# A change to a kernel

A Trainium2 kernel in raw Bass. Each change is traced through the code before it is run; then its result is given, and at the end why.

## The inputs

From the reference program:

~~~python
kernel_name = 'mk_decoder_preln_d1_seqx_r8_6490e1'
~~~

The reference program's inputs, by name, type and shape:

~~~text
x: float32 [16, 128, 256]
ctx_512: float32 [16, 128, 64]
L0_attn_Wr: float32 [256, 256]
L0_attn_br: float32 [256]
L0_attn_Wk: float32 [256, 256]
L0_attn_bk: float32 [256]
L0_attn_Wv: float32 [256, 256]
L0_attn_bv: float32 [256]
L0_attn_Wg: float32 [256, 256]
L0_attn_bg: float32 [256]
L0_attn_Wo: float32 [256, 256]
L0_attn_bo: float32 [256]
L0_attn_ln_g: float32 [256]
L0_attn_ln_b: float32 [256]
L0_attn_maa_k: float32 [256]
L0_attn_maa_v: float32 [256]
L0_attn_maa_r: float32 [256]
L0_attn_maa_g: float32 [256]
L0_attn_time_decay: float32 [32]
L0_attn_time_faaaa: float32 [32]
L0_xattn_Wq: float32 [256, 256]
L0_xattn_Wkv_expand: float32 [512, 64]
L0_xattn_Wout: float32 [256, 256]
L0_ffn_router_w: float32 [8, 256]
L0_ffn_w_gate: float32 [8, 256, 176]
L0_ffn_w_up: float32 [8, 256, 176]
L0_ffn_w_down: float32 [8, 176, 256]
L0_ffn_sw_gate: float32 [256, 704]
L0_ffn_sw_up: float32 [256, 704]
L0_ffn_sw_down: float32 [704, 256]
L0_ffn_shared_gate_w: float32 [256]
~~~

## The kernel

This version passes the check below. Parts that the changes do not touch are left out, as marked.

~~~python
from contextlib import ExitStack
import concourse.bass as bass
from concourse import mybir
F32 = mybir.dt.float32
F32R = mybir.dt.float32r
BF16 = mybir.dt.bfloat16
I32 = mybir.dt.int32
ALU = mybir.AluOpType
ACT = mybir.ActivationFunctionType
AX = mybir.AxisListType.X
P = 128
NEG = -1.0e30
def decoder_layer(nc, x, ctx_in, Wr, br, Wk, bk, Wv, bv, Wg, bg, Wo, bo, ln_g, ln_b,
                  maa_k, maa_v, maa_r, maa_g, time_decay, time_faaaa, Wq, Wkv, Wout,
                  router_w, w_gate, w_up, w_down, sw_gate, sw_up, sw_down, shared_gate_w, out):
    B, T, C = x.shape
    H = time_decay.shape[0]
    N = C // H
    L = ctx_in.shape[2]
    XH = 16
    XD = C // XH
    E, _, I = w_gate.shape
    SI = sw_gate.shape[1]
    KC = C // P
    GB = 4
    NG = B // GB
    GT = GB * T
    HT = GT // 2
    NR = E * I
    NF = NR + SI
    FB = -(-NF // P)
    FP = FB * P
# ... lines 33 to 38 left out
    with es:
# ... lines 40 to 45 left out
        def sem(name):
            return es.enter_context(nc.semaphore(name))
        ident = sb("ident", [P, P], F32)
        identb = sb("identb", [P, P], BF16)
        wA = sb("wA", [P, 4, KC, C], F32)
        wO = sb("wO", [P, KC, C], F32)
        wX = sb("wX", [P, 2, KC, C], F32)
# ... lines 53 to 55 left out
        wGl, rawG = sb_with_view("wGl", "rawG", [P, KC, FP])
        wUl, rawU = sb_with_view("wUl", "rawU", [P, KC, FP])
        wDl, rawD = sb_with_view("wDl", "rawD", [P, FB, C])
        wDh, rawS = sb_with_view("wDh", "rawS", [P, FB, C])
        wRh = sb("wRh", [P, KC, E + 2], F32R)
        wRl = sb("wRl", [P, KC, E + 2], F32R)
        maskS = sb("maskS", [P, P], BF16)
        selc = sb("selc", [P, XH], BF16)
        onesp = sb("onesp", [P, 2, 2 * XD], F32)
        decay = sb("decay", [P, H, P], F32)
        bvB = sb("bvB", [P, C], F32)
        boB = sb("boB", [P, C], F32)
        cols = sb("cols", [P, 9, KC], F32)
        BR, BK, BG, LNG, LNB, MR, MK, MV, MG = range(9)
        mhalf = sb("mhalf", [P, GB], F32)
        rev = sb("rev", [P, E], F32)
        headvar = sb("headvar", [P, KC, H], F32)
        headsel = sb("headsel", [P, KC, P], F32)
        mcol = sb("mcol", [P, 4], F32)
        xcol = sb("xcol", [P, 2], F32)
        xTf, pexB = sb_with_view("xTf", "pexB", [P, 2, KC, GT])
# ... lines 77 to 89 left out
        A = sb("A", [P, 10240], F32)
# ... lines 91 to 96 left out
        VW = 4 * N
        vpad = A[:, 4096:5120].rearrange("p (s n) -> p s n", s=2)
# ... lines 99 to 105 left out
        xvp = A[:, R2 + 2048:R2 + 4096].rearrange("p (b h n) -> p b h n", b=GB, h=XH)
# ... lines 107 to 115 left out
        xT1 = A[:, 1024:2048].rearrange("p (k n) -> p k n", k=KC)
        qT = A[:, 5120:6144].rearrange("p (m t) -> p m t", m=KC)
# ... lines 118 to 123 stand in the diff
            return pex2 if g == 0 and b % 2 else pex
        def attend_bank(g, b):
            return score_base(g, b) if g == 0 else 4
        tok2 = A[:, 5120:6144].rearrange("p (b c) -> p b c", b=GB)
        S = sb("S", [P, 400], F32)
# ... lines 129 to 132 left out
        lg = small(GB, E + 2)
# ... lines 134 to 140 left out
        td = S[:, 320:320 + H]
        tf = S[:, 352:352 + H]
        dist = A[:, R2 + 3656:R2 + 3656 + P]
        v_mean = A[:, R2 + 3784:R2 + 3784 + KC * H].rearrange("p (k h) -> p k h", k=KC)
        v_sum = A[:, R2 + 3848:R2 + 3848 + KC * H].rearrange("p (k h) -> p k h", k=KC)
        b_mean = A[:, R2 + 3912:R2 + 3912 + H]
        cwD = nc.dram_tensor("cw_rows", (NG, E + 1, GT), F32, kind="Internal").ap()
        PSB = es.enter_context(nc.psum_tensor("bank", [P, 8, 512], F32))
        PS = [PSB[:, i, :] for i in range(8)]
        row_in = sem("row_in")
        decay_in = sem("decay_in")
        edge_in = sem("edge_in")
        bias_in = sem("bias_in")
        w_in = [sem(f"w_in{n}") for n in range(9)]
        f_in = sem("f_in")
        ident_made = sem("ident_made")
        consts = sem("consts")
        pads = sem("pads")
        rw_zero = sem("rw_zero")
        w_tp = sem("w_tp")
        w_taken = sem("w_taken")
        v_centred = sem("v_centred")
        router_lo = sem("router_lo")
        head_step = sem("head_step")
        mask_cols = sem("mask_cols")
# ... lines 166 to 175 stand in the diff
        xres_in = sem("xres_in")
        ctx_arrived = sem("ctx_arrived")
# ... lines 178 to 197 left out
        y_part = sem("y_part")
# ... lines 199 to 209 left out
        xvp_zero = sem("xvp_zero")
# ... lines 211 to 250 left out
        x3_ready = sem("x3_ready")
        out_done = sem("out_done")
# ... lines 253 to 268 stand in the diff
            return n + 1 if n < W_V else n
        wd = w_down.rearrange("e i h -> (e i) h")
        RB = NR // P
        SB = SI // P
        FW = [(wGh, wGl, rawG, 0), (wGh, wGl, rawG, 1), (wUh, wUl, rawU, 0), (wUh, wUl, rawU, 1)]
        FD = [(0, 6), (6, RB), (RB, RB + SB)]
        NFW = len(FW) + len(FD) + 1
        def split_part(n, pool_side):
            if n < 4:
                hi, lo, raw, k = FW[n]
                w = slice(FCUT, NF) if pool_side else slice(0, FCUT)
                return hi[:, k, w], lo[:, k, w], raw[:, k, w]
            if n < 7:
                j0, j1 = FD[n - 4]
                cut = j0 + 2 * (j1 - j0) // 3
                w = slice(cut, j1) if pool_side else slice(j0, cut)
                return wDh[:, w, :], wDl[:, w, :], rawD[:, w, :]
            return wDh[0:64, FB - 1, :], wDl[0:64, FB - 1, :], rawD[0:64, FB - 1, :]
        FCUT = 2 * NF // 3
        def split_hi(n):
            if n < 4:
                hi, lo, raw, k = FW[n]
                return hi[:, k, 0:NF], raw[:, k, 0:NF]
            if n < 7:
                j0, j1 = FD[n - 4]
                return wDh[:, j0:j1, :], rawD[:, j0:j1, :]
            return wDh[0:64, FB - 1, :], rawD[0:64, FB - 1, :]
        F_LANDED = [32, 64, 96, 128, 144, 160, 176, 192]
        def expert_rows(j):
            cuts = sorted({j * P, min((j + 1) * P, NF)} | {n * I for n in range(1, E + 1) if j * P < n * I < (j + 1) * P})
            return [(a - j * P, b - j * P, min(a // I, E)) for a, b in zip(cuts, cuts[1:])]
        def cw_bank(g):
            return 6 if g + 1 < NG else 1
        CW_DMAS = [len(expert_rows(n % FB)) for n in range(FN)]
# ... lines 303 to 305 left out
        POINTS = ["n0", "n1", "n2", "n3", "n4", "n5"] + [f"x{b}{p}" for b in range(GB) for p in "abc"] + ["y0", "r0", "r1"]
        COUNT = dict(n0=1, n1=2, n2=3, n3=2, n4=2, n5=2, y0=1, r0=3, r1=1)
# ... lines 308 to 310 left out
        LAST = dict(COUNT, n2=2, n5=1, r0=5)
        assert sum(COUNT.values()) == sum(LAST.values()) == TICKS
        def ticks_at(g, point):
# ... lines 314 to 323 stand in the diff
            sp.dma_start(td, time_decay.partition_broadcast(P)).then_inc(decay_in, 16)
            for n, v in ((MR, maa_r), (MK, maa_k), (MV, maa_v), (MG, maa_g), (BR, br), (BK, bk), (BG, bg)):
                with nc.allow_non_contiguous_dma(reason="256 values"):
# ... lines 327 to 341 stand in the diff
                for k in range(KC):
                    ks = slice(k * P, (k + 1) * P)
                    sp.dma_start(raw[:, k, 0:NR].rearrange("p (e i) -> p e i", e=E), we[:, ks, :].rearrange("e p i -> p e i")).then_inc(f_in, 16)
                    sp.dma_start(raw[:, k, NR:NF], ws[ks, :]).then_inc(f_in, 16)
            for (j0, j1), src in zip(FD, (wd, wd, sw_down)):
                s0 = (j0 - (RB if j0 >= RB else 0)) * P
                sp.dma_start(rawD[:, j0:j1, :], src[s0:s0 + (j1 - j0) * P, :].rearrange("(j p) c -> p j c", p=P)).then_inc(f_in, 16)
            sp.dma_start(rawD[0:64, FB - 1, :], sw_down[SB * P:SI, :]).then_inc(f_in, 16)
            def ffn_tick(f, n):
                c = f * FN + n
                if n < FN:
                    if c >= CWS:
                        sp.wait_ge(h_scaled, c - CWS + 1)
                    for a, b, e in expert_rows(n % FB):
                        hs = slice((n // FB) * HT, (n // FB + 1) * HT)
                        sp.dma_start(cwb[a:b, c % CWS, :], cwD[f, e, hs].partition_broadcast(b - a)).then_inc(cwb_in[c % CWS], 16)
                for half, when in ((0, FB + 8), (1, TICKS - 1)):
                    if n == when:
                        sp.wait_ge(x3_ready, f * 2 + half + 1)
                        bs = slice(f * GB + 2 * half, f * GB + 2 * half + 2)
                        sp.dma_start(out[bs].rearrange("b t c -> t b c"), res[:, f % 2, 2 * half:2 * half + 2, :]).then_inc(out_done, 16)
            def point(g, name):
                if g:
                    for n in ticks_at(g, name):
                        ffn_tick(g - 1, n)
# ... lines 367 to 391 left out
        def _(pool):
            done = [0]
            def made(ins):
                done[0] += 1
                ins.then_inc(consts, 1)
                pool.wait_ge(consts, done[0])
            made(pool.memset(ident[:], 0.0))
            made(pool.affine_select(out=ident[:], in_=ident[:], compare_op=ALU.not_equal, fill=1.0, base=0,
                                    pattern=[[-1, P]], channel_multiplier=1))
            pool.sem_inc(ident_made, 1)
            pool.iota(dist, pattern=[[1, P]], base=-1, channel_multiplier=-1,
                      allow_small_or_imprecise_dtypes=True).then_inc(dist_made, 1)
            pool.wait_ge(dist_made, 1)
            pool.tensor_scalar(dist, dist, 0.0, None, ALU.max).then_inc(dist_made, 1)
            made(pool.memset(mhalf[:], -0.5))
            made(pool.memset(headvar[:], 1.0 / N))
# ... lines 408 to 414 stand in the diff
                pool.tensor_scalar(ve[:, i, :], mv[:, i, :, 1], LN_EPS, None, ALU.add).then_inc(ln_var[s], 1)
                pool.wait_ge(ln_var[s], g + 1)
                pool.tensor_tensor(rstd[:, i, :], ve[:, i, :], mhalf[:], ALU.pow).then_inc(ln_rstd[s], 1)
            layer_rstd(0, 0)
            def zero_edge(g):
                if g:
# ... lines 421 to 431 stand in the diff
                    pool.wait_ge(r_ready, g * 2 + m + 1)
                if u == 0:
                    pool.wait_ge(mask_cols, 1)
                    if g:
                        pool.wait_ge(xn_turned[2], g * 4)
                if u >= 2:
# ... lines 438 to 474 stand in the diff
                    pool.wait_ge(h_hi, c + 1)
                    pool.tensor_tensor(hT[:, c % 2, 1, :], hb[:, c % 2, :], hT[:, c % 2, 0, :].bitcast(F32),
                                       ALU.subtract).then_inc(h_lo, 1)
                if n < FN:
                    c = f * FN + n
# ... lines 480 to 504 stand in the diff
                point(g, "n3")
                point(g, "n4")
                point(g, "n5")
                for b in range(GB):
# ... lines 509 to 512 left out
                    for i in range(4):
                        pool.wait_ge(p_exp, g * 16 + 4 * b + i + 1)
                        e3 = weights_of(g, b)[:, i, :].rearrange("p (h t) -> p h t", h=4)
                        pool.affine_select(out=e3, in_=e3, compare_op=ALU.is_ge, fill=0.0, base=0,
                                           pattern=[[0, 4], [1, T]], channel_multiplier=-1).then_inc(p_ready, 1)
# ... lines 518 to 526 left out
                if g + 1 < NG:
                    receptance(g + 1, 0)
                    receptance(g + 1, 1)
            for n in range(TICKS):
                ffn_tick(NG - 1, n)
# ... lines 532 to 539 stand in the diff
                act.wait_ge(w_tp, n + 1)
                act.activation(dst, PS[W_BANK[n]][:, :].rearrange("p (i o) -> p i o", i=KC), ACT.Copy).then_inc(w_taken, 1)
            take_weight(0, wA[:, 0])
            take_weight(1, wA[:, 1])
            take_weight(3, wA[:, 3])
            def mixed_input(g):
                act.wait_ge(xn_turned[0], g * 4 + 4)
                act.wait_ge(edge_zero, g + 1)
                act.activation(xnT[:, 0, :, 1:T + 1], PS[2][:, :].rearrange("p (b t) -> p b t", b=GB), ACT.Copy).then_inc(xnT_act, 1)
            def take_rk(g):
                if g == 0:
                    act.wait_ge(row_in, 16 * 8)
                for m in range(2):
                    act.wait_ge(proj_done, g * 8 + m + 1)
                    act.activation(rT[:, m, :], PS[4 if m == 0 else 2][:, :], ACT.Identity, bias=cols[:, BR, m:m + 1]).then_inc(r_ready, 1)
                for m in range(2):
                    act.wait_ge(proj_done, g * 8 + 2 + m + 1)
                    act.activation(kT[:, m, :], PS[3 + m][:, :], ACT.Identity, bias=cols[:, BK, m:m + 1]).then_inc(k_ready, 1)
            def take_g(g):
                for m in range(2):
                    act.wait_ge(proj_done, g * 8 + 6 + m + 1)
                    act.activation(gact[:, m, :], PS[4 if m == 0 else 2][:, :], ACT.Silu, bias=cols[:, BG, m:m + 1]).then_inc(g_ready, 1)
            def pad_v(g, u):
                half, b = u // 4, u % 4
# ... lines 564 to 570 stand in the diff
                               vt[:, b, half * P:(half + 1) * P].rearrange("p (h n) -> p h n", n=N), ACT.Copy).then_inc(vpad_ready, 1)
            def take_y(g, e):
                act.wait_ge(y_part, g * 8 + 2 * (e + 1))
                if e:
                    act.wait_ge(var_done, g * 4 + e)
                act.activation(y_part_of(e), PS[4][:, 0:QT], ACT.Copy).then_inc(y_copied, 1)
                act.activation(y_sq, PS[4][:, 0:QT], ACT.Square).then_inc(y_squared, 1)
            def ffn_tick(f, n):
                if 1 <= n <= FN:
# ... lines 580 to 583 left out
                    act.activation(hT[:, c % 2, 0, :], hb[:, c % 2, :], ACT.Copy).then_inc(h_hi, 1)
                if n < FN:
                    c = f * FN + n
                    act.wait_ge(gu_ready, c + 1)
# ... lines 588 to 618 stand in the diff
                for e in range(3):
# ... lines 620 to 625 stand in the diff
                point(g, "n0")
                act.wait_ge(kp_ready, g * 4 + 4)
                if g == 0:
                    act.wait_ge(mask_cols, 2)
                for m in range(2):
                    for w in range(2):
                        act.activation(kbd[:, m, w, :].rearrange("p (q e t) -> p e q t", q=2, e=2),
                                       PSB[:, 1:3, m * HT:(m + 1) * HT].rearrange("p e (q t) -> p e q t", q=2), ACT.Copy,
                                       scale=xcol[:, w:w + 1]).then_inc(kbd_ready, 1)
                point(g, "n1")
# ... lines 636 to 682 left out
                act.activation(r_e[:], r_z[:], ACT.Exp).then_inc(r_exp, 1)
                if g + 1 < NG:
                    take_g(g + 1)
                act.wait_ge(cw_turned, g + 1)
                act.activation(cwT, PS[cw_bank(g)][0:E + 1, :], ACT.Copy).then_inc(cwT_ready, 1)
# ... lines 688 to 690 left out
        def _(pe):
# ... lines 692 to 697 stand in the diff
                        last = nc.tensor.transpose(bank[:, o * P:(o + 1) * P], kv_raw[:, o].rearrange("p d l -> p (d l)"), ident[:])
                elif n == W_RT:
                    for k in range(KC):
                        last = nc.tensor.transpose(bank[:, k * (E + 2):(k + 1) * (E + 2)], rw_raw[:, k * P:(k + 1) * P],
                                                   ident[0:E + 2, 0:E + 2])
                else:
# ... lines 704 to 710 stand in the diff
                    pe.wait_ge(xn_ready[s], g * 4 + b + 1)
                    for k in range(KC):
                        last = nc.tensor.transpose(PS[bank + k][:, b * T:(b + 1) * T], src[:, b, k * P:(k + 1) * P], ident[:])
                    last.then_inc(xn_turned[s], 1)
            RING = [4, 2, 3]
            def project(g, i):
                for m in range(2):
# ... lines 718 to 727 left out
                    for k in range(KC):
                        c = 2 * i + k
                        pe.wait_ge(xm_ready, g * 8 + c + 1)
                        if i == 2:
                            for b in range(2):
                                t = slice((2 * m + b) * T, (2 * m + b + 1) * T)
                                last = mm(bank[:, b * C:(b + 1) * C], xm[:, c % 4, t], wA[:, i, k, :],
# ... lines 735 to 742 left out
            def gate_up(f, n):
# ... lines 744 to 750 left out
                for a, wh, wl in ((0, wGh, wGl), (HT, wUh, wUl)):
                    for k in range(KC):
                        last = three(PS[5 + c % 2][:, a:a + HT], wh[:, k, js], wl[:, k, js], xTf[:, 0, k, t], xTf[:, 1, k, t],
                                     k == 0, k == 1, True)
                last.then_inc(gu_ready, 1)
            def down(f, n):
# ... lines 757 to 760 left out
                hi, lo = hT[:, c % 2, 0, :], hT[:, c % 2, 1, :]
                for b in range(2):
# ... lines 763 to 766 left out
                    last = mm(o, lo[:, t], wDh[:, j, :], start=False, stop=j == FB - 1, skip_group_check=True)
# ... lines 768 to 773 left out
            def point(g, name):
                if g:
                    for n in ticks_at(g, name):
                        ffn_tick(g - 1, n)
            pe.wait_ge(ident_made, 1)
# ... lines 779 to 794 stand in the diff
                    if u == 0:
                        if g == 0:
                            pe.wait_ge(w_taken, taken_by_act(8))
# ... lines 798 to 920 left out
                def key_scores(b):
# ... lines 922 to 928 left out
                    for h in range(4):
                        for i in range(4):
                            rows = slice(32 * i, 32 * i + 32)
                            last = mm(PS[score_base(g, b) + i][:, h * T:(h + 1) * T], kbd[rows, h // 2, h % 2, t], qT[rows, h // 2, t], start=False, stop=True,
# ... lines 933 to 935 left out
                def attend(b):
                    pe.wait_ge(p_ready, g * 16 + 4 * b + 4)
                    if b and g:
                        pe.wait_ge(yT_ready, g * 4 + b)
                    for m in range(2):
                        for s in range(2):
                            for w in range(2):
                                for i in range(4):
                                    v = xvp[:, b, 8 * m + 2 * i + w, :] if s == 0 else onesp[:, w, :]
                                    a = (2 * s + m) * T
                                    last = mm(PS[attend_bank(g, b)][32 * i:32 * i + 32, a:a + T], v, weights_of(g, b)[:, i, (2 * m + w) * T:(2 * m + w + 1) * T],
                                              start=w == 0, stop=w == 1, skip_group_check=True)
                    last.then_inc(o_part, 1)
                if g == 0:
                    query_scores(0)
                    query_scores(1)
                    for b in (0, 2):
                        turn_maxima(b)
                        key_scores(b)
# ... lines 955 to 964 stand in the diff
                        query_scores(b)
# ... lines 966 to 970 left out
                        attend(b)
# ... lines 972 to 997 left out
                for b in range(GB):
                    last = nc.tensor.transpose(PS[cw_bank(g)][0:E + 1, b * T:(b + 1) * T], cw[:, b, :], ident[:])
# ... lines 1000 to 1007 left out
        def _(dve):
            tt, ts, stt = nc.vector.tensor_tensor, nc.vector.tensor_scalar, nc.vector.scalar_tensor_tensor
            def pair(bank):
                return bank[:, :].rearrange("p (b c) -> p b c", b=2)
            def layer_stats(s, g, src):
                i = 0 if s == 0 else 1
                for b in range(GB):
                    nc.vector.bn_stats(st[:, i, b, :], src[:, b, :]).then_inc(ln_stats[s], 1)
# ... lines 1016 to 1018 left out
            def layer_apply(s, g, src, dst):
                i = 0 if s == 0 else 1
                dve.wait_ge(ln_rstd[s], g + 1)
# ... lines 1022 to 1035 stand in the diff
                dve.wait_ge(edge_zero, g + 1)
                nc.vector.tensor_copy(xnT[:, 1, :, 1:T + 1], PS[3][:, :].rearrange("p (b t) -> p b t", b=GB)).then_inc(xnT_dve, 1)
                dve.wait_ge(xnT_act, g + 1)
                tt(XX[:, 0], xnT[:, 0, :, 0:T], xnT[:, 0, :, 1:T + 1], ALU.subtract).then_inc(xx_ready, 1)
                dve.wait_ge(xnT_dve, g + 1)
                tt(XX[:, 1], xnT[:, 1, :, 0:T], xnT[:, 1, :, 1:T + 1], ALU.subtract).then_inc(xx_ready, 1)
            def mixed_input(g, c):
                i, k = c // 2, c % 2
                if c < 2:
                    dve.wait_ge(xx_ready, g * 2 + c + 1)
                if c >= 4:
                    dve.wait_ge(proj_done, g * 8 + 2 * (i - 2) + 2)
                stt(xm[:, c % 4, :].rearrange("p (b t) -> p b t", b=GB), XX[:, k], cols[:, MR + i, k:k + 1],
                    xnT[:, k, :, 1:T + 1], ALU.mult, ALU.add).then_inc(xm_ready, 1)
            def take_v(g):
                for q in range(2):
                    dve.wait_ge(proj_done, g * 8 + 4 + q + 1)
# ... lines 1053 to 1102 stand in the diff
            def ffn_tick(f, n):
                if n - 3 in (FB - 1, FN - 1):
                    half = (n - 3) // FB
                    dve.wait_ge(down_done, f * FN + (half + 1) * FB)
                    r = res[:, f % 2, 2 * half:2 * half + 2, :]
                    tt(r, pair(PS[7]), r, ALU.add).then_inc(x3_ready, 1)
                if n < FN:
                    c = f * FN + n
                    dve.wait_ge(silu_done, c + 1)
                    tt(hb[:, c % 2, :], hb[:, c % 2, :], PS[5 + c % 2][:, HT:GT], ALU.mult).then_inc(gu_used, 1)
            def point(g, name):
# ... lines 1114 to 1130 stand in the diff
                    if u >= 2 and i == 0:
                        dve.wait_ge(y_part, g * 8 + u - 1)
                    tt(att[:, (u % 2) * 4 + i, :].rearrange("p (j t) -> p j t", j=4),
                       PS[SCORE_BANKS[(4 * u + i) % 7]][:, :].rearrange("p (j t) -> p j t", j=4),
                       decay[:, first:first + 4, :], ALU.mult).then_inc(pt_ready, 1)
# ... lines 1136 to 1143 stand in the diff
                        dve.wait_ge(s_ready, g * 32 + 32)
                        ins = ts(gn_var, PS[4][:, 2 * P:3 * P], GN_EPS, None, ALU.add)
                    else:
                        dve.wait_ge(gn_step, g * GN_STEPS + n)
                        n -= 1
                        if n == 0:
                            ins = tt(gn_var, PS[4][:, 3 * P:4 * P], gn_var, ALU.add)
                        elif n == 1:
                            ins = ts(gn_y.bitcast(I32), gn_var.bitcast(I32), 1, None, ALU.logical_shift_right)
# ... lines 1153 to 1208 left out
                def attended(b):
                    dve.wait_ge(o_part, g * 4 + b + 1)
                    if b:
                        dve.wait_ge(yT_ready, g * 4 + b)
                    nc.vector.reciprocal(rec, PS[attend_bank(g, b)][:, 2 * P:4 * P]).then_inc(rec_ready, 1)
                    dve.wait_ge(rec_ready, g * 4 + b + 1)
                    tt(yT[:, :, b * T:(b + 1) * T], PS[attend_bank(g, b)][:, 0:2 * P].rearrange("p (m t) -> p m t", m=KC),
                       rec.rearrange("p (m t) -> p m t", m=KC), ALU.mult).then_inc(yT_ready, 1)
                if g == 0:
                    maxima(0)
                    maxima(1)
                    dve.wait_ge(x_in, 16 * (g + 2))
# ... lines 1221 to 1233 stand in the diff
                    for b in range(GB):
                        maxima(b)
# ... lines 1236 to 1320 left out
~~~

## The check

Each version is built for the chip and then run in the instruction-level simulator with its race detector on. The run must end, and the outputs must be finite and agree with the reference within bounds. A version can fail by a data race, a semaphore race, a deadlock, NaN or inf, wrong values, a read of memory that it has not written, or a refusal by the build. The simulator fills memory that was never written with NaN and refuses most reads of bytes that still belong to an earlier tile.

## Change 1, to the kernel above

~~~diff
--- before.py
+++ after.py
@@ -118,6 +118,7 @@
         pex = A[:, 0:2048].rearrange("p (i n) -> p i n", i=4)
         yT = gact
         pex2 = pexB[:].rearrange("p z k n -> p (z k) n")
+        bonus = pexB[:].rearrange("p z k n -> p (z k n)").rearrange("p (h t) -> p h t", h=H // 2)
         def score_base(g, b):
             return 4 * (b % 2) if g == 0 else 0
         def weights_of(g, b):
@@ -166,10 +167,11 @@
         dist_made = sem("dist_made")
         td_exp = sem("td_exp")
         td_neg = sem("td_neg")
-        decay_arg = sem("decay_arg")
         decay_exp = sem("decay_exp")
         decay_cut = sem("decay_cut")
-        decay_ready = sem("decay_ready")
+        decay_low = sem("decay_low")
+        decay_high = sem("decay_high")
+        bonus_made = sem("bonus_made")
         f_hi = sem("f_hi")
         f_lo = [sem("f_lo_dve"), sem("f_lo_pool")]
         x_in = sem("x_in")
@@ -253,16 +255,17 @@
         R_EXP = 14
         R_STEPS = 20
         GN_STEPS = 13
-        CONSTS = 2 + 1 + 3 + 1 + 3 * GB + 2 + 2 + E + 9 + 3
+        HEADVAR_MADE = 2 + 1 + 3
+        CONSTS = HEADVAR_MADE + 1 + 3 * GB + 2 + 2 + E + 9 + 3
         block = es.enter_context(nc.Block())
-        sq = [Wr, Wk, Wv, Wg, None, Wo, Wq, Wout, None]
-        W_V, W_KV, W_RT = 2, 4, 8
+        sq = [Wr, Wk, Wv, Wg, Wo, Wq, Wout]
+        W_V, W_O, W_Q, W_OUT, W_KV, W_RT = 2, 4, 5, 6, 7, 8
         sq_raw = [rawS[:].rearrange("p j c -> p (j c)")[:, n * 512:(n + 1) * 512].rearrange("p (o i) -> p o i", o=KC) for n in range(7)]
-        raw_of = {0: 0, 1: 1, 2: 2, 3: 3, 5: 4, 6: 5, 7: 6}
         flatS = rawS[:].rearrange("p j c -> p (j c)")
         kv_raw = flatS[:, 3584:4096].rearrange("p (o d l) -> p o d l", o=4, d=2)
         rw_raw = flatS[0:E + 2, 4096:4096 + C]
-        W_BANK = [0, 1, 5, 6, 7, 0, 1, 5, 6]
+        W_BANK = [0, 1, 5, 6, 7, 0, 1, 6, 7]
+        W_SINCE = {W_Q: 0, W_OUT: 1, W_KV: 3, W_RT: W_O}
         W_EARLY = 4
         SCORE_BANKS = [0, 1, 2, 3, 5, 6, 7]
         def taken_by_act(n):
@@ -314,10 +317,9 @@
             count = LAST if g == NG - 1 else COUNT
             first = sum(count[p] for p in POINTS[:POINTS.index(point)])
             return range(first, first + count[point])
-        PIECES = ["n0", "n2", "n3", "n5", "x0a", "x0b", "x2a", "x2b"]
-        assert len(PIECES) == NFW
-        def piece_at(point):
-            return PIECES.index(point) if point in PIECES else None
+        HIGH_AT = dict(n1=(3, 4), n2=(5, 6, 7))
+        LOW_AT = dict(n2=(0,), n3=(1,), n5=(2, 3), x0a=(4, 5), x2a=(6, 7))
+        LOW_POOL_AT = dict(n5=(3,), x1c=(4,), x3c=(5, 6))
         @block.sync
         def _(sp):
             sp.dma_start(tokx, x[0:GB].rearrange("b t c -> t b c")).then_inc(x_in, 16)
@@ -327,15 +329,15 @@
                     sp.dma_start(cols[:, n, :], v.rearrange("(k p) -> p k", p=P)).then_inc(row_in, 16)
             sp.dma_start(tf, time_faaaa.partition_broadcast(P)).then_inc(row_in, 16)
             sp.dma_start(bvB[:], bv.partition_broadcast(P)).then_inc(bias_in, 16)
-            for n, v in ((LNG, ln_g), (LNB, ln_b)):
-                with nc.allow_non_contiguous_dma(reason="256 values"):
-                    sp.dma_start(cols[:, n, :], v.rearrange("(k p) -> p k", p=P)).then_inc(edge_in, 16)
-            sp.dma_start(boB[:], bo.partition_broadcast(P)).then_inc(edge_in, 16)
             for d in range(2):
                 sp.dma_start(kv_raw[:, :, d, :], Wkv.rearrange("(o p) l -> p o l", p=P)).then_inc(w_in[W_KV], 16)
             sp.wait_ge(rw_zero, 1)
             sp.dma_start(rw_raw[0:E, :], router_w).then_inc(w_in[W_RT], 16)
             sp.dma_start(rw_raw[E:E + 1, :], shared_gate_w.unsqueeze(0)).then_inc(w_in[W_RT], 16)
+            for n, v in ((LNG, ln_g), (LNB, ln_b)):
+                with nc.allow_non_contiguous_dma(reason="256 values"):
+                    sp.dma_start(cols[:, n, :], v.rearrange("(k p) -> p k", p=P)).then_inc(edge_in, 16)
+            sp.dma_start(boB[:], bo.partition_broadcast(P)).then_inc(edge_in, 16)
             for n in range(W_EARLY):
                 sp.wait_ge(w_in[n], 16)
             for raw, we, ws in ((rawG, w_gate, sw_gate), (rawU, w_up, sw_up)):
@@ -408,7 +410,20 @@
             for base, sign in ((0, 1), (N - 1, -1)):
                 made(pool.affine_select(out=headvar[:], in_=headvar[:], compare_op=ALU.is_ge, fill=0.0, base=base,
                                         pattern=[[sign * P, KC], [-sign * N, H]], channel_multiplier=sign))
-            headvar_made = done[0]
+            assert done[0] == HEADVAR_MADE, done[0]
+            made(pool.memset(vpad, 0.0))
+            VPAD_MADE = done[0]
+            made(pool.memset(identb[:], 0.0))
+            made(pool.affine_select(out=identb[:], in_=identb[:], compare_op=ALU.not_equal, fill=1.0, base=0,
+                                    pattern=[[-1, P]], channel_multiplier=1))
+            made(pool.memset(maskS[:], 0.0))
+            made(pool.affine_select(out=maskS[:], in_=maskS[:], compare_op=ALU.is_ge, fill=NEG, base=0,
+                                    pattern=[[-1, P]], channel_multiplier=1))
+            made(pool.memset(onesp[:], 0.0))
+            for w in range(2):
+                made(pool.memset(onesp[:, w, XD * w:XD * w + XD], 1.0))
+            for n in range(E):
+                made(pool.memset(rev[:, n:n + 1], float(E - n)))
             def layer_rstd(s, g):
                 i = 0 if s == 0 else 1
                 pool.wait_ge(ln_mean[s], g * 4 + 4)
@@ -421,11 +436,6 @@
                     pool.wait_ge(o_part, g * 4)
                 pool.memset(xnT[:, :, :, 0:1], 0.0).then_inc(edge_zero, 1)
             zero_edge(0)
-            made(pool.memset(vpad, 0.0))
-            for hs in (slice(0, H // 2), slice(H // 2, H)):
-                pool.wait_ge(decay_exp, 1 + hs.start // (H // 2))
-                pool.affine_select(out=decay[:, hs, :], in_=decay[:, hs, :], compare_op=ALU.is_gt, fill=0.0, base=0,
-                                   pattern=[[0, H // 2], [1, P]], channel_multiplier=-1).then_inc(decay_cut, 1)
             def receptance(g, u):
                 m, b = u // 4, u % 4
                 if b == 0:
@@ -438,37 +448,33 @@
                     pool.wait_ge(s_ready, g * 32 + 4 * (u - 1))
                 pool.tensor_tensor(rbd[:, u % 2, :, :], rT[:, m, b * T:(b + 1) * T].unsqueeze(1).to_broadcast([P, 4, T]),
                                    mcol[:].unsqueeze(2).to_broadcast([P, 4, T]), ALU.mult).then_inc(rbd_ready, 1)
-            receptance(0, 0)
-            receptance(0, 1)
             for b in range(GB):
                 rows = headsel[32 * b:32 * b + 32]
                 made(pool.memset(rows, 1.0))
                 for base, sign in ((0, 1), (N - 1, -1)):
                     made(pool.affine_select(out=rows, in_=rows, compare_op=ALU.is_ge, fill=0.0, base=base,
                                             pattern=[[sign * P, KC], [sign, P]], channel_multiplier=-sign * N))
-            made(pool.memset(identb[:], 0.0))
-            made(pool.affine_select(out=identb[:], in_=identb[:], compare_op=ALU.not_equal, fill=1.0, base=0,
-                                    pattern=[[-1, P]], channel_multiplier=1))
-            made(pool.memset(maskS[:], 0.0))
-            made(pool.affine_select(out=maskS[:], in_=maskS[:], compare_op=ALU.is_ge, fill=NEG, base=0,
-                                    pattern=[[-1, P]], channel_multiplier=1))
-            for n in range(E):
-                made(pool.memset(rev[:, n:n + 1], float(E - n)))
             made(pool.memset(selc[:], 0.0))
             for base in range(0, -P, -XH):
                 made(pool.affine_select(out=selc[:], in_=selc[:], compare_op=ALU.not_equal, fill=1.0, base=base,
                                         pattern=[[-1, XH]], channel_multiplier=1))
-            made(pool.memset(onesp[:], 0.0))
-            for w in range(2):
-                made(pool.memset(onesp[:, w, XD * w:XD * w + XD], 1.0))
             assert done[0] == CONSTS, done[0]
+            def decay_cut_half(n):
+                hs = slice(n * H // 2, (n + 1) * H // 2)
+                pool.wait_ge(decay_exp, n + 1)
+                pool.affine_select(out=decay[:, hs, :], in_=decay[:, hs, :], compare_op=ALU.is_gt, fill=0.0, base=0,
+                                   pattern=[[0, H // 2], [1, P]], channel_multiplier=-1).then_inc(decay_cut, 1)
+            def diagonal(n):
+                hs = slice(H // 2 + n * H // 4, H // 2 + (n + 1) * H // 4)
+                pool.tensor_tensor(decay[:, hs, :], decay[:, hs, :], bonus[:, n * H // 4:(n + 1) * H // 4, :], ALU.add).then_inc(decay_high, 1)
+            decay_cut_half(0)
+            receptance(0, 0)
+            receptance(0, 1)
+            decay_cut_half(1)
+            pool.wait_ge(decay_cut, 2)
+            pool.wait_ge(bonus_made, 2)
             for t in (wGh, wGl, wUh, wUl):
                 pool.memset(t[:, :, NF:FP].bitcast(F32), 0.0).then_inc(pads, 1)
-            pool.wait_ge(pads, 4)
-            pool.wait_ge(w_tp, 9)
-            for t in (wDh, wDl):
-                pool.memset(t[64:P, FB - 1, :].bitcast(F32), 0.0).then_inc(pads, 1)
-            pool.wait_ge(pads, 6)
             def ffn_tick(f, n):
                 if 1 <= n <= FN:
                     c = f * FN + n - 1
@@ -480,25 +486,38 @@
                     pool.wait_ge(gu_used, c + 1)
                     pool.wait_ge(cwb_in[c % CWS], cwb_landed(f, n))
                     pool.tensor_tensor(hb[:, c % 2, :], hb[:, c % 2, :], cwb[:, c % CWS, :], ALU.mult).then_inc(h_scaled, 1)
+            def split_low(n):
+                pool.wait_ge(f_hi, n + 1)
+                hi, lo, raw = split_part(n, True)
+                pool.tensor_tensor(lo, raw, hi.bitcast(F32), ALU.subtract).then_inc(f_lo[1], 1)
             def point(g, name):
                 if g:
                     for n in ticks_at(g, name):
                         ffn_tick(g - 1, n)
-                elif piece_at(name) is not None and piece_at(name) < NFW - 1:
-                    n = piece_at(name)
-                    pool.wait_ge(f_hi, n + 1)
-                    hi, lo, raw = split_part(n, True)
-                    pool.tensor_tensor(lo, raw, hi.bitcast(F32), ALU.subtract).then_inc(f_lo[1], 1)
+                else:
+                    for n in LOW_POOL_AT.get(name, ()):
+                        split_low(n)
             for g in range(NG):
                 for u in range(2, 8):
                     receptance(g, u)
-                pool.wait_ge(y_part, g * 8 + 8)
-                pool.memset(xvp, 0.0).then_inc(xvp_zero, 1)
-                point(g, "n0")
+                    if g == 0 and u == 2:
+                        diagonal(0)
+                    elif g == 0 and u == 3:
+                        diagonal(1)
+                    elif g == 0 and u >= 5:
+                        split_low(u - 5)
                 if g == 0:
                     pool.wait_ge(edge_in, 48)
                 pool.wait_ge(xres_in, g * 16 + 16)
                 pool.tensor_tensor(res[:, g % 2], res[:, g % 2], boB[:].unsqueeze(1).to_broadcast([P, GB, C]), ALU.add).then_inc(xbo_ready, 1)
+                pool.wait_ge(y_part, g * 8 + 8)
+                pool.memset(xvp, 0.0).then_inc(xvp_zero, 1)
+                if g == 0:
+                    pool.wait_ge(w_tp, 9)
+                    for t in (wDh, wDl):
+                        pool.memset(t[64:P, FB - 1, :].bitcast(F32), 0.0).then_inc(pads, 1)
+                    pool.wait_ge(pads, 6)
+                point(g, "n0")
                 point(g, "n1")
                 point(g, "n2")
                 layer_rstd(1, g)
@@ -532,8 +551,7 @@
         @block.scalar
         def _(act):
             for n, src in enumerate(sq):
-                if src is not None:
-                    act.dma_start(sq_raw[raw_of[n]], src.rearrange("(o p) i -> p o i", p=P)).then_inc(w_in[n], 16)
+                act.dma_start(sq_raw[n], src.rearrange("(o p) i -> p o i", p=P)).then_inc(w_in[n], 16)
             act.wait_ge(decay_in, 16)
             act.activation(td, td, ACT.Exp).then_inc(td_exp, 1)
             def take_weight(n, dst):
@@ -564,7 +582,7 @@
                 if u == 0:
                     act.wait_ge(v_ready, g * 2 + 2)
                     if g == 0:
-                        act.wait_ge(consts, 2 + 4 + 1)
+                        act.wait_ge(consts, HEADVAR_MADE + 1)
                 if u >= 2:
                     act.wait_ge(y_part, g * 8 + u - 1)
                 act.activation(vpad[:, u % 2, :].rearrange("p (h n) -> p h n", n=VW)[:, :, 0:N],
@@ -588,31 +606,46 @@
                     if c >= 2:
                         act.wait_ge(h_lo, c - 1)
                     act.activation(hb[:, c % 2, :], PS[5 + c % 2][:, 0:HT], ACT.Silu).then_inc(silu_done, 1)
+            def split_high(n):
+                act.wait_ge(f_in, F_LANDED[n])
+                if n == 4:
+                    act.wait_ge(w_tp, 9)
+                hi, raw = split_hi(n)
+                act.activation(hi, raw, ACT.Copy).then_inc(f_hi, 1)
             def point(g, name):
                 if g:
                     for n in ticks_at(g, name):
                         ffn_tick(g - 1, n)
-                elif piece_at(name) is not None:
-                    n = piece_at(name)
-                    act.wait_ge(f_in, F_LANDED[n])
-                    if n == 4:
-                        act.wait_ge(w_tp, 9)
-                    hi, raw = split_hi(n)
-                    act.activation(hi, raw, ACT.Copy).then_inc(f_hi, 1)
+                else:
+                    for n in HIGH_AT.get(name, ()):
+                        split_high(n)
+            def decay_powers(n):
+                if n == 0:
+                    act.wait_ge(td_neg, 1)
+                    act.wait_ge(dist_made, 2)
+                for h in range(n * H // 2, (n + 1) * H // 2):
+                    last = act.activation(decay[:, h, :], dist, ACT.Exp, scale=td[:, h:h + 1])
+                last.then_inc(decay_exp, 1)
+            def bonus_half(n):
+                if n == 0:
+                    act.wait_ge(row_in, 16 * 8)
+                for h in range(n * H // 4, (n + 1) * H // 4):
+                    last = act.activation(bonus[:, h, :], ident[:], ACT.Copy, scale=tf[:, H // 2 + h:H // 2 + h + 1])
+                last.then_inc(bonus_made, 1)
+            bonus_half(0)
             mixed_input(0)
-            for n in range(2):
-                act.wait_ge(decay_arg, n + 1)
-                hs = slice(n * H // 2, (n + 1) * H // 2)
-                act.activation(decay[:, hs, :], decay[:, hs, :], ACT.Exp).then_inc(decay_exp, 1)
+            take_weight(W_O, wO[:])
+            take_weight(W_Q, wX[:, 0])
+            take_weight(W_OUT, wX[:, 1])
+            decay_powers(0)
             take_rk(0)
-            take_g(0)
+            decay_powers(1)
+            bonus_half(1)
             act.wait_ge(w_tp, W_KV + 1)
             act.activation(wK[:], PS[W_BANK[W_KV]][:, :], ACT.Copy).then_inc(w_taken, 1)
-            take_weight(5, wO[:])
-            take_weight(6, wX[:, 0])
-            take_weight(7, wX[:, 1])
             act.wait_ge(w_tp, W_RT + 1)
             act.activation(wRh[:], PS[W_BANK[W_RT]][:, 0:KC * (E + 2)].rearrange("p (k e) -> p k e", k=KC), ACT.Copy).then_inc(w_taken, 1)
+            take_g(0)
             for g in range(NG):
                 pad_v(g, 0)
                 pad_v(g, 1)
@@ -620,6 +653,8 @@
                     pad_v(g, 2 * e + 2)
                     pad_v(g, 2 * e + 3)
                     take_y(g, e)
+                    if g == 0:
+                        split_high(e)
                 take_y(g, 3)
                 act.wait_ge(ctx_turned, g + 1)
                 act.activation(cT, PS[0][:, 0:HT], ACT.Copy).then_inc(cT_ready, 1)
@@ -692,6 +727,8 @@
             mm = nc.tensor.matmul
             def turn_weight(n):
                 pe.wait_ge(w_in[n], 32 if n in (W_KV, W_RT) else 16)
+                if n in W_SINCE:
+                    pe.wait_ge(w_taken, taken_by_act(W_SINCE[n]))
                 bank = PS[W_BANK[n]]
                 if n == W_KV:
                     for o in range(4):
@@ -704,7 +741,7 @@
                     for i in range(KC):
                         for o in range(KC):
                             last = nc.tensor.transpose(bank[:, i * C + o * P:i * C + (o + 1) * P],
-                                                       sq_raw[raw_of[n]][:, o, i * P:(i + 1) * P], ident[:])
+                                                       sq_raw[n][:, o, i * P:(i + 1) * P], ident[:])
                 last.then_inc(w_tp, 1)
             def turn_norm(s, g, src, bank):
                 for b in range(GB):
@@ -779,16 +816,15 @@
             for n in range(W_EARLY):
                 turn_weight(n)
             turn_norm(0, 0, tokx, 2)
-            pe.wait_ge(w_taken, taken_by_act(W_EARLY - 1))
+            for n in range(W_EARLY, W_KV):
+                turn_weight(n)
             project(0, 0)
             project(0, 1)
+            turn_weight(W_KV)
+            turn_weight(W_RT)
             pe.wait_ge(v_centred, 1)
             project(0, 2)
             project(0, 3)
-            for n in range(W_EARLY, 9):
-                if n == 8:
-                    pe.wait_ge(w_taken, 3)
-                turn_weight(n)
             for g in range(NG):
                 def scores(u):
                     m, t = u // 4, slice((u % 4) * T, (u % 4 + 1) * T)
@@ -955,10 +991,9 @@
                         turn_maxima(b + 1)
                         key_scores(b + 1)
                         attend(b)
+                        attend(b + 1)
                         if b == 0:
                             query_scores(2)
-                        attend(b + 1)
-                        if b == 0:
                             query_scores(3)
                 else:
                     for b in range(GB):
@@ -1022,14 +1057,16 @@
                 for b in range(GB):
                     ts(dst[:, b, :], src[:, b, :], mv[:, i, b, 0:1], rstd[:, i, b:b + 1], ALU.subtract, ALU.mult).then_inc(xn_ready[s], 1)
             nc.vector.memset(rw_raw, 0.0).then_inc(rw_zero, 1)
+            dve.wait_ge(consts, HEADVAR_MADE)
+            nc.vector.tensor_reduce(mcol[:], headvar[:, 0, 0:P // N].rearrange("p (q j) -> p j q", j=4), AX, ALU.add).then_inc(head_step, 1)
+            dve.wait_ge(head_step, 1)
+            ts(mcol[:], mcol[:], float(N), None, ALU.mult).then_inc(mask_cols, 1)
+            dve.wait_ge(mask_cols, 1)
+            nc.vector.tensor_reduce(xcol[:], mcol[:].rearrange("p (w j) -> p w j", w=2), AX, ALU.add).then_inc(mask_cols, 1)
             dve.wait_ge(td_exp, 1)
             ts(td, td, 1.0e30, -1.0, ALU.min, ALU.mult).then_inc(td_neg, 1)
             dve.wait_ge(x_in, 16)
             layer_stats(0, 0, tokx)
-            def decay_args(n):
-                hs = slice(n * H // 2, (n + 1) * H // 2)
-                tt(decay[:, hs, :], dist.unsqueeze(1).to_broadcast([P, H // 2, P]), td[:, hs].unsqueeze(2).to_broadcast([P, H // 2, P]),
-                   ALU.mult).then_inc(decay_arg, 1)
             layer_apply(0, 0, tokx, tokx)
             def input_differences(g):
                 dve.wait_ge(xn_turned[0], g * 4 + 4)
@@ -1053,50 +1090,38 @@
                     if q == 0:
                         dve.wait_ge(xm_ready, g * 8 + 8)
                         if g == 0:
-                            dve.wait_ge(head_step, 5)
+                            dve.wait_ge(head_step, 6)
                     tt(vt[:, 2 * q:2 * q + 2, :], pair(PS[2 if q == 0 else 3]), bvB[:].unsqueeze(1).to_broadcast([P, 2, C]),
                        ALU.add).then_inc(v_ready, 1)
-            def decay_diagonal(n):
-                dve.wait_ge(decay_cut, n + 1)
-                for h in range(n * H // 2, (n + 1) * H // 2):
-                    stt(decay[:, h, :], ident[:], tf[:, h:h + 1], decay[:, h, :], ALU.mult, ALU.add).then_inc(decay_ready, 1)
             input_differences(0)
             dve.wait_ge(row_in, 16 * 8)
             for c in range(4):
                 mixed_input(0, c)
-            dve.wait_ge(td_neg, 1)
-            dve.wait_ge(dist_made, 2)
-            decay_args(0)
             dve.wait_ge(w_tp, W_V + 1)
             by_head = PS[W_BANK[W_V]][:, :].rearrange("p (k h n) -> p k h n", k=KC, n=N)
             nc.vector.tensor_reduce(v_sum, by_head, AX, ALU.add).then_inc(head_step, 1)
-            dve.wait_ge(head_step, 1)
+            dve.wait_ge(head_step, 2)
             ts(v_mean, v_sum, 1.0 / N, None, ALU.mult).then_inc(head_step, 1)
-            dve.wait_ge(head_step, 2)
+            dve.wait_ge(head_step, 3)
             for k in range(KC):
                 ins = tt(wA[:, 2, k, :].rearrange("p (h n) -> p h n", n=N), by_head[:, k],
                          v_mean[:, k, :].unsqueeze(2).to_broadcast([P, H, N]), ALU.subtract)
             ins.then_inc(v_centred, 1)
+            mixed_input(0, 4)
+            mixed_input(0, 5)
             dve.wait_ge(bias_in, 16)
             bv_head = bvB[:].rearrange("p (h n) -> p h n", n=N)
             nc.vector.tensor_reduce(b_mean, bv_head, AX, ALU.add).then_inc(head_step, 1)
-            dve.wait_ge(head_step, 3)
+            dve.wait_ge(head_step, 4)
             ts(b_mean, b_mean, 1.0 / N, None, ALU.mult).then_inc(head_step, 1)
-            dve.wait_ge(head_step, 4)
+            dve.wait_ge(head_step, 5)
             tt(bv_head, bv_head, b_mean.unsqueeze(2).to_broadcast([P, H, N]), ALU.subtract).then_inc(head_step, 1)
-            mixed_input(0, 4)
-            mixed_input(0, 5)
-            decay_args(1)
             mixed_input(0, 6)
             mixed_input(0, 7)
-            decay_diagonal(0)
+            dve.wait_ge(decay_cut, 1)
+            for h in range(H // 2):
+                stt(decay[:, h, :], ident[:], tf[:, h:h + 1], decay[:, h, :], ALU.mult, ALU.add).then_inc(decay_low, 1)
             take_v(0)
-            dve.wait_ge(consts, 2 + 1 + 3)
-            nc.vector.tensor_reduce(mcol[:], headvar[:, 0, 0:P // N].rearrange("p (q j) -> p j q", j=4), AX, ALU.add).then_inc(head_step, 1)
-            dve.wait_ge(head_step, 6)
-            ts(mcol[:], mcol[:], float(N), None, ALU.mult).then_inc(mask_cols, 1)
-            dve.wait_ge(mask_cols, 1)
-            nc.vector.tensor_reduce(xcol[:], mcol[:].rearrange("p (w j) -> p w j", w=2), AX, ALU.add).then_inc(mask_cols, 1)
             dve.wait_ge(w_taken, taken_by_act(W_RT))
             tt(wRl[:], PS[W_BANK[W_RT]][:, 0:KC * (E + 2)].rearrange("p (k e) -> p k e", k=KC), wRh[:].bitcast(F32),
                ALU.subtract).then_inc(router_lo, 1)
@@ -1114,17 +1139,17 @@
                 if g:
                     for n in ticks_at(g, name):
                         ffn_tick(g - 1, n)
-                elif piece_at(name) is not None:
-                    n = piece_at(name)
-                    dve.wait_ge(f_hi, n + 1)
-                    hi, lo, raw = split_part(n, False)
-                    tt(lo, raw, hi.bitcast(F32), ALU.subtract).then_inc(f_lo[0], 1)
+                else:
+                    for n in LOW_AT.get(name, ()):
+                        dve.wait_ge(f_hi, n + 1)
+                        hi, lo, raw = split_part(n, False)
+                        tt(lo, raw, hi.bitcast(F32), ALU.subtract).then_inc(f_lo[0], 1)
             for g in range(NG):
                 X = res[:, g % 2]
                 def weigh(u, i):
                     first = 16 * (u // 4) + 4 * i
                     if g == 0 and i == 0 and u % 4 == 0:
-                        dve.wait_ge(decay_ready, (u // 4 + 1) * H // 2)
+                        dve.wait_ge(*((decay_low, H // 2) if u == 0 else (decay_high, 2)))
                     if u == 1 and i == 2 and g:
                         dve.wait_ge(cw_out, 16 * g)
                     dve.wait_ge(s_ready, g * 32 + 4 * u + i + 1)
@@ -1136,8 +1161,6 @@
                 for u in range(8):
                     for i in range(4):
                         weigh(u, i)
-                    if g == 0 and u == 1:
-                        decay_diagonal(1)
                 def norm_step(n):
                     if n == 0:
                         dve.wait_ge(var_done, g * 4 + 4)
@@ -1221,13 +1244,11 @@
                     layer_stats(0, g + 1, tokx)
                     point(g, "x0a")
                     attended(0)
+                    attended(1)
                     maxima(2)
-                    attended(1)
                     maxima(3)
                     layer_apply(0, g + 1, tokx, tokx)
-                    point(g, "x0b")
                     point(g, "x2a")
-                    point(g, "x2b")
                     attended(2)
                     attended(3)
                 else:
~~~

### Trace

1. Hunks in order.
- New view `bonus` over `pexB`. `decay_arg` and `decay_ready` go; `decay_low`, `decay_high`, `bonus_made` come.
- `HEADVAR_MADE`; weights renumbered (O, Q, OUT, KV, RT = 4..8); `W_BANK` is now 0,1,5,6,7,0,1,6,7; `W_SINCE` added.
- `PIECES` becomes `HIGH_AT`, `LOW_AT`, `LOW_POOL_AT`.
- SP: the `edge_in` loads move behind the router loads.
- Pool: constants move early; decay cut, `diagonal`, pads, `split_low` and the `res` add move.
- ACT: decay powers are made directly from `dist`; the bonus is built; `take_g(0)` moves behind KV and RT; `split_high(e)` enters the y loop.
- PE: weight order, and `attend(b+1)` before `query_scores(2)`.
- DVE: `mcol`/`xcol` move first, `head_step` is renumbered, the decay code is cut down, `attended(1)` precedes `maxima(2)`.

2. Constants. Two for ident, one for mhalf and three for headvar give 6 = `HEADVAR_MADE`. Then vpad is 7, identb 2, maskS 2, onesp 3, rev E, headsel 12, selc 9. The sum equals `CONSTS`. ACT waits `HEADVAR_MADE + 1` = 7, which is vpad. DVE reads headvar after 6. Closed.

3. Weight numbering on ACT. The takes are 0, 1, 3, O, Q, OUT, KV, RT, so `w_taken` runs 1..8. `taken_by_act(n)` gives n+1 below 2, else n: 0→1, 1→2, 3→3, 4→4, 8→8. All agree.
Bank reuse: Q in bank 0 waits 1; OUT in bank 1 waits 2; KV in bank 6 waits 3; RT in bank 7 waits 4. Bank 5 keeps W_V until DVE centres it. The scores slot in bank 5 comes after project(0,2), which is behind `pe.wait_ge(v_centred, 1)`.

4. The removed `pe.wait_ge(w_taken, taken_by_act(W_EARLY - 1))` guarded wA. project(0,0) and (0,1) read wA[0] and wA[1]; turning OUT has already waited 2. project(0,3) reads wA[3]; turning KV waited 3. project(0,2) has v_centred. Closed by `W_SINCE`.

5. Start-up cycle? ACT's bonus_half(0) needs row_in 128, which is eight DMAs by SP. Its ident is ordered, because take_weight(0) waited w_tp and PE waited ident_made.
mixed_input(0) needs edge_zero (Pool, before any decay wait) and xn_turned. Then come O, Q, OUT at w_tp 5, 6, 7, which PE reaches before project. decay_powers(0) needs td_neg and dist_made 2; both come early. take_rk needs projections 1..4, whose xm 1..4 DVE makes before v_centred.
PE then turns KV and RT (w_taken 3, 4) and waits v_centred. DVE goes on: xm 5, 6 need proj_done 2; xm 7, 8 need proj_done 4. Its wait decay_cut 1 comes from Pool's first cut, fed by decay_powers(0), which precedes take_rk on ACT. take_v follows. project(0,3) may wait for v_ready there, and nothing on that path waits for project(0,3). No cycle.

6. head_step: mcol 1, v_sum 2, v_mean 3, b_mean 4, scaled mean 5, bvB 6. The waits 1, 2, 3, 4, 5 and take_v's 6 match.

7. Decay. bonus has H//2 heads of P. The score indexing reaches `16 * (u // 4) + 4 * i` plus 4, which gives H = 32, so bonus is 16·128 = 2048 words. pexB is 2·2·512 = 2048. It fits.
bonus[h] is ident times tf[16+h]. `diagonal(0)` adds bonus 0..7 to heads 16..23, and `diagonal(1)` adds 8..15 to 24..31. Pool first waited decay_cut 2 and bonus_made 2. weigh(4,0) waits decay_high 2, and weigh(0,0) waits decay_low 16, one increment per head of the DVE loop.
exp(td·dist), the cut and the added diagonal keep the old formula. A Copy with a [P,1] scale is a legal ACTIVATE: the Trainium skill, on ScalarE, gives scale as an immediate or a per-partition pointer.

8. Could bonus be overwritten before it is read? pexB serves as pex2 only in attention of group 0, behind y, which needs weigh(4..7) and so decay_high. Ordered. Could dist be overwritten? xvp overlaps it, and its memset waits y_part 8. Other tenants of that part of A are in left-out lines; scores still wait w_taken 8, which ACT issues behind decay_powers(1).

9. take_g(0) against scores. Formerly w_taken 8 followed take_g(0) on ACT, so the printed `pe.wait_ge(w_taken, taken_by_act(8))` also ordered the reads of PS[4] and PS[2]. Now RT is taken first, so that wait no longer covers take_g. scores(0) writes banks 0..3, PS[2] included.
Does another wait cover it? Bank 3 holds v's second half, read by DVE. ACT's w_taken never implied v_ready 2, so scores needed some other order behind DVE's read of bank 3 even before. For g ≥ 1 the printed wait does not run at all, while take_g(g) also reads PS[2]. Those waits are in the left-out lines from 798. The printed lines show neither g_ready nor its absence; this remains an open exposure. The write to PS[4] is safe, since y needs vpad_ready, issued by ACT after take_g.

10. RT in bank 7. DVE's wRl reads it after w_taken 8. scores slot 6 (u=1, i=2) writes bank 7, where before the bank was 6, slot 5. A router_lo wait guarding slot 5 also precedes slot 6 on PE. The line itself is left out.

11. Splits. ACT does n = 0, 1, 2 in the y loop, then 3, 4 at n1 and 5, 6, 7 at n2: f_hi 1..8 in order. DVE lows run 0; 1; 2, 3; 4, 5; 6, 7. Pool does 0, 1, 2; 3; 4; 5, 6, which is seven, the old count.
Does Pool block? split_low(0) follows receptance 5 and needs f_hi 1, after take_y(0) at y_part 2. split_low(1) follows receptance 6 and needs y_part 4. split_low(2) follows receptance 7 and needs y_part 6. Each needs only receptances already issued. wDh aliases rawS, and split_high(4) waits w_tp 9.
f_in is shared by DMAs in flight, and the Trainium skill's DMA page warns that a partial count can be met by a later DMA. The thresholds and DMA order are unchanged, but the first waits now come earlier; the exposure is in kind the old one.

12. Pads. The G/U pads touch columns NF:FP and the splits 0:NF. The wD pads cover partitions 64..127 of block FB-1 and the DMA 0..63; w_tp 9 precedes. All six increments remain.

13. The `res` add before the xvp memset waits edge_in 48 and xres_in. Pool's point n0 now comes after it. SP's tick at n0 waits only for earlier h_scaled, so no cycle is visible. The xres load itself is left out.

14. Attention, group 0. attend(0) uses bank 0 and attend(1) bank 4. PE runs both, then the queries. DVE runs attended(0), attended(1), then maxima(2). attended(1) needs o_part 2, which no longer stands behind query_scores(2); query_scores(2) reuses banks 0..3 after DVE's reads. Both sides moved together.

15. Weighing. Counts, banks and waits in the printed lines agree, and no deadlock was found. The riskiest new access is scores(0) writing PS[2] while take_g(0) may read it. Step 9 shows that scores must carry further consumer waits for later groups, which makes a g_ready wait likely but unseen. Forecast: it passes, with a data race at PS[2] as the main alternative.

Verdict before the run: it passes the check (chance of passing: 66 in 100).

### Result

The version failed with a semaphore race.

~~~text
SemaphoreRace: Activation (I-1670) waits for semaphore $113 f_in >= 32, which can be met by SP (I-80) (incremented it to 16), SP (I-81) (incremented it to 32) and also by SP (I-90) (incremented it to 176), SP (I-91) (incremented it to 192): on hardware the wait may pass after either.
~~~

## Trying a fix

Step 11 named this exposure, but wrongly passed it as the old one. ACT's I-1670 waits `f_in` >= 32 for I-80 and I-81; unordered I-90 and I-91 can supply it. The earlier `split_high(e)` sets it off. Only the full 192 identifies landed data, without relying on unseen `f_in` uses.

~~~diff
--- before.py
+++ after.py
@@ -608,5 +608,5 @@
                     act.activation(hb[:, c % 2, :], PS[5 + c % 2][:, 0:HT], ACT.Silu).then_inc(silu_done, 1)
             def split_high(n):
-                act.wait_ge(f_in, F_LANDED[n])
+                act.wait_ge(f_in, F_LANDED[-1])
                 if n == 4:
                     act.wait_ge(w_tp, 9)
~~~

Twelve DMAs add 16 each, so 192 needs all of them and no other set can meet the wait. Every split is covered, and the splits keep their new places. The DMAs wait only for `rw_zero` and the early weights, so the larger count should close no cycle. A fault hidden behind this message, such as the PS[2] exposure of step 9 or a later reordered access, remains the main risk. Chance of passing: 80 in 100.

The patched version failed with a data race.

~~~text
RaceCondition: Serialization hazard (Pool instruction with Q7 core 4 writing SBUF partitions 64-79 then Pool instruction with Q7 core 0 writing SBUF partitions 64-79): the earlier instruction is Pool instruction #74 and engine Pool is only synchronized with Pool instructions through #71 when the current instruction issues; two Q7 cores both reading, or both writing, the same 16 SBUF partitions at the same time can corrupt data and hang the Pool engine (seen on trn2 hardware). Make the Pool engine wait for the earlier instruction's completion before it issues the current one.
Earlier instruction:
I-627 :  PL Memset wait:S[y_part]>=8 out=[dt.float32@A_set+8192:[[10240, 128], [1, 2048]]] mode=Const constant=0  update:S[xvp_zero]++1
Current instruction:
I-629 :  PL Memset wait:S[w_tp]>=9 out=[dt.float32@wDh_set+282624:[[4352, 64], [1, 256]]] mode=Const constant=0  update:S[pads]++1
~~~

### A second try, on top of the first

The first try's fault is gone: no `f_in` message remains, and another fault that it hid now shows. I-627 clears `xvp` over partitions 0-127, so Q7 core 4 writes 64-79. I-629 clears `t[64:P, FB - 1, :]`; cores count from its start partition, so core 0 writes 64-79. The change moved these pads behind the `xvp` memset and dropped the `pads` >= 4 wait in front of them. Their `w_tp` >= 9 reports PE's work, not Pool #74; Pool is synchronized only through #71. A repair can wait for I-627's own `xvp_zero` increment. That wait also covers #72 and #73, since each core finishes its earlier shares first. The two pads share a start partition, and `pads` >= 6 closes them. The printed `headsel` pieces already wait through `made`.

~~~diff
--- before.py
+++ after.py
@@ -514,4 +514,5 @@
                 pool.memset(xvp, 0.0).then_inc(xvp_zero, 1)
                 if g == 0:
+                    pool.wait_ge(xvp_zero, 1)
                     pool.wait_ge(w_tp, 9)
                     for t in (wDh, wDl):
~~~

I-627 raises `xvp_zero` to 1 itself and waits only for `y_part`, so the added Pool wait is met without help from a later instruction and closes no cycle. No Q7 core can then still be on `xvp` or the work before it when the pads start at partition 64. The order of the other moved work is unchanged. A further hidden race in the attention reordering or in left-out lines is the remaining risk. Chance of passing: 82 in 100.

The patched version passed the check.

The run confirms that both messages are gone, not what a chip does, since the patched version was not run on one. The `xvp_zero` wait cures the Pool fault: it holds the pads until the `xvp` clear, and the Pool work before it, has completed. The first try's wait for 192 cures its own, but over-orders: `split_high(0)` now waits for all twelve loads. Its "Only the full 192" holds only while the pieces share one semaphore.

## Why change 1 failed

The first rule comes from the Trainium skill's DMA page: loads in flight that share a semaphore can fill each other's count, and completion is not FIFO per issuing engine. Before the change the first `f_in` wait stood at `point(g, "n0")`, after `take_y(g, 3)` and the `ctx_turned` wait. The printed lines do not show whether the loads were ordered before that point or had only landed by then; some of the lines that could decide it are left out. The page reports stale data measured on trn2 with shared counts; this kernel was not run there.

The second rule is that consecutive Pool instructions are no barrier between Q7 cores. Before, `pads` >= 4 protected the pads.

The trace in hindsight. Step 11 reached the first place and closed it wrongly. It noted that a partial count can be met by a later DMA and that the first waits come earlier, then ended: "the exposure is in kind the old one". That assumed that a hazard present in a passing kernel would go on passing, though the change had moved the very wait to a point in front of whatever had shielded it. The printed code showed that no wait stands between the loads, though not whether ACT was ordered after them at the old point.

Step 12 compared the pads' columns and partitions with the splits and the DMA, and counted their increments. It did not ask which Pool instruction now comes before a pad that starts at partition 64. The diff prints that order.

The `PS[2]` exposure of step 9 was ranked first, but neither message reports it, and the patched version passed without a line there being touched. That settles nothing about a chip.

To carry over. When a change moves a wait on a semaphore shared by several DMAs in flight to an earlier point, test whether each load that the wait does not count is ordered after the wait or after the loads that it counts. An unchanged threshold that passed at a later point is no evidence of order at the earlier one. When it moves a Pool instruction or drops a Pool wait, look at every earlier Pool instruction that another Q7 core may still be running on the same 16 partitions, as a different start partition can bring about, and check that Pool has waited for its completion.
